# A change to a kernel

A Trainium2 kernel in raw Bass. Each change is traced through the code before it is run; then its result is given, and at the end why.

## The inputs

From the reference program:

~~~python
kernel_name = 'mk_adaln_attn_ffn_d1_seqx_r8_3fd736'
~~~

The reference program's inputs, by name, type and shape:

~~~text
x: float32 [4, 256, 256]
cond_2048: float32 [4, 256]
L0_cond_W_ih: float32 [256, 768]
L0_cond_W_hh: float32 [256, 768]
L0_cond_b_ih: float32 [768]
L0_cond_b_hh: float32 [768]
L0_attn_Wq: float32 [256, 2048]
L0_attn_bq: float32 [2048]
L0_attn_Wk: float32 [256, 2048]
L0_attn_bk: float32 [2048]
L0_attn_Wv: float32 [256, 2048]
L0_attn_bv: float32 [2048]
L0_attn_Wo: float32 [2048, 256]
L0_attn_bo: float32 [256]
L0_cond2_W_emb: float32 [256, 512]
L0_cond2_b_emb: float32 [512]
L0_cond2_g_norm: float32 [256]
L0_cond2_W_qkv: float32 [256, 768]
L0_cond2_g_q: float32 [16]
L0_cond2_g_k: float32 [16]
L0_cond2_W_out: float32 [256, 256]
L0_ffn_gate_w: float32 [16, 256]
L0_ffn_expert_gate_up: float32 [16, 352, 256]
L0_ffn_expert_down: float32 [16, 256, 176]
L0_ffn_shared_gate_up: float32 [1408, 256]
L0_ffn_shared_down: float32 [256, 704]
L0_ffn_shared_gate_vec: float32 [1, 256]
~~~

## The kernel

This version passes the check below. Parts that the changes do not touch are left out, as marked.

~~~python
from contextlib import ExitStack
import numpy as np
import concourse.bass as bass
from concourse import mybir
# ... lines 5 to 11 stand in the diff
B, T, D = 4, 256, 256
J = D // P
NT = B * T
TILES = NT // P
HALF = 512
H2, DH2 = 16, 16
TC = T // P
E, TOPK, INTER, SHARED = 16, 4, 176, 704
HID = E * INTER + SHARED
NCH = -(-HID // P)
# ... lines 22 to 29 stand in the diff
    def inc(self, instruction, by=1):
        instruction.then_inc(self.sem, by)
        self.n += by
        return self.n
def cut(place, shapes):
    views, start = [], 0
    for shape in shapes:
        n = int(np.prod(shape[1:]))
        view = place[:, start:start + n]
        views.append(view.rearrange("p (a n) -> p a n", a=shape[1]) if len(shape) == 3 else view)
        start += n
    return views
def ahead(nc, stack, tag, shapes, sems, place=None):
    tensors = cut(place, shapes.values()) if place is not None else [
        stack.enter_context(nc.sbuf_tensor(f"{n}_{tag}", s, F32)) for n, s in shapes.items()]
    held = dict(zip(shapes, tensors))
    for name in sems:
# ... lines 47 to 290 stand in the diff
        "wo": [P, 2, D + 1]},
        ("const_in", "x_in", "wkv_in0", "wkv_in1", "wo_in0", "wo_in1"))
def attention_loads(sp, dram, a, x1):
    for dst, name in ((a["mask"], "mask"), (a["ident"], "ident"), (a["bo"], "bo")):
        sp.dma_start(dst[:], dram[name]).then_inc(a["const_in"], 16)
    sp.dma_start(a["wkv"][:, 0], dram["wkv"][0]).then_inc(a["wkv_in0"], 16)
    sp.dma_start(a["wo"][:, 0], dram["wo"][0]).then_inc(a["wo_in0"], 16)
    sp.dma_start(a["wkv"][:, 1], dram["wkv"][1]).then_inc(a["wkv_in1"], 16)
    sp.dma_start(x1[:], dram["xr"]).then_inc(a["x_in"], 16)
def attention_block(nc, dram, held, wq, gruT, QT, x1, load_ahead):
    scale = float(DH1) ** -0.5
    units = H1 * B
    with ExitStack() as ctx:
        def sb(name, shape, dt=F32):
            return ctx.enter_context(nc.sbuf_tensor(name, shape, dt))
        def sem(name):
            return ctx.enter_context(nc.semaphore(name))
        mask, ident, bo, wkv, wo = held["mask"], held["ident"], held["bo"], held["wkv"], held["wo"]
        qh = sb("qh", [P, 2, B, T])
        kh = sb("kh", [P, 2, B, T])
        vh = sb("vh", [P, 2, B, TC * DH1])
        logits = sb("logits", [P, 2, 3 * P])
        probs = sb("probs", [P, 2, 3 * P])
        probsT = sb("probsT", [P, 3 * P])
        g_hi = sb("g_hi", [P, J, B, T], F32R)
        g_lo = sb("g_lo", [P, J, B, T], F32R)
        wk_hi = sb("wk_hi", [P, 2, J * P], F32R)
        wk_lo = sb("wk_lo", [P, 2, J * P], F32R)
        wo_hi = sb("wo_hi", [P, 2, D], F32R)
        wo_lo = sb("wo_lo", [P, 2, D], F32R)
        oT_hi = sb("oT_hi", [P, T], F32R)
        oT_lo = sb("oT_lo", [P, T], F32R)
        zeros = sb("zeros", [P, D])
        waiter_p = sb("waiter_p", [1, 1])
        ones = sb("ones", [1, P])
        waiter = sb("waiter", [P, 1])
        waiter_o = sb("waiter_o", [P, 1])
        rmax = sb("rmax", [P, 2, TC])
        nmax = sb("nmax", [P, 2, TC])
# ... lines 330 to 332 left out
        S = [ctx.enter_context(nc.psum_tensor(f"S{i}", [P, HALF], F32)) for i in range(2)]
# ... lines 334 to 337 left out
        q_psum, q_read = sem("q_psum_a"), sem("q_read_a")
        ones_ready, zeros_ready, g_hi_ready, g_lo_ready = (sem(n) for n in (
            "ones_ready", "zeros_ready_a", "g_hi_ready", "g_lo_ready"))
        wk_hi_written, wk_split, wo_hi_written, wo_split = (sem(n) for n in (
            "wk_hi_written", "wk_split", "wo_hi_written", "wo_split"))
        qh_ready, s_psum, k_psum, v_psum, t_psum, o_psum, op_done = (sem(n) for n in (
            "qh_ready", "s_psum", "k_psum", "v_psum", "t_psum", "o_psum", "op_done"))
        k_ready, v_ready, pT_ready, oT_hi_ready, oT_ready = (sem(n) for n in (
            "k_ready", "v_ready", "pT_ready", "oT_hi_ready", "oT_ready"))
        max_ready, nmax_ready, exp_done, rinv_ready, p_ready, x1_ready = (sem(n) for n in (
# ... lines 348 to 357 left out
        def _(sp):
            sp.wait_ge(q_read, H1 + 1)
# ... lines 360 to 374 left out
        def _(pe):
# ... lines 376 to 380 left out
            def k_unit_parts(par, b, bank):
                n = 0
                for j in range(J):
                    cols = slice(j * P, (j + 1) * P)
# ... lines 385 to 409 left out
            def left_query(n):
                place, c = H1 + (n > 0), (n - 1) % H1
                if n >= B:
                    pe.wait_ge(q_read, n - B + 1)
# ... lines 414 to 418 left out
                mm.then_inc(q_psum, 1)
# ... lines 420 to 433 left out
            pe.wait_ge(q_read, H1 + 1)
# ... lines 435 to 443 left out
            def head(i, h, par, last):
                for b in range(B):
# ... lines 446 to 475 left out
                    pe.matmul(OB[:, P:T], vh[:, par, b, DH1:2 * DH1], probsT[:, 2 * P:3 * P],
                              start=False, stop=True, skip_group_check=True).then_inc(o_psum, 1)
# ... lines 478 to 483 left out
        def _(act):
            def key(par, b, bank, n):
                act.wait_ge(k_psum, n + 1)
                nc.scalar.activation(kh[:, par, b, :], bank[:, 0:T], ACT.Identity,
                                     bias=wkv[:, par, 2 * J * P:2 * J * P + 1]).then_inc(k_ready, 1)
            def exps(n, par):
                act.wait_ge(nmax_ready, n + 1)
                for tc in range(TC):
                    c = slice(tc * P, (2 * tc + 1) * P)
                    a = nc.scalar.activation(probs[:, par, c], logits[:, par, c], ACT.Exp,
                                             bias=nmax[:, par, tc:tc + 1],
                                             accum_out=rsum[:, par, tc:tc + 1])
                a.then_inc(exp_done, 1)
            for b in range(B):
                nc.scalar.activation(g_hi[:, :, b, :], gruT[:, :, b, LEADING:],
                                     ACT.Copy).then_inc(g_hi_ready, 1)
            for b in range(B):
                key(0, b, (OB, S[1])[b % 2], b)
                for n in left_after[b]:
                    place, c = H1 + (n > 0), (n - 1) % H1
                    act.wait_ge(q_psum, n + 1)
                    nc.scalar.activation(QT[:, place, :, :, c],
                                         acc[n % B][:, 0:B * QB].rearrange("p (b t) -> p b t", b=B),
                                         ACT.Identity,
                                         bias=wq[:, c, J * P:J * P + 1]).then_inc(q_read, 1)
            exps(0, 0)
            def head(i, h, par, last):
                for b in range(B):
# ... lines 512 to 522 left out
                    nc.scalar.activation(oT_hi[:], OB[:, 0:T], ACT.Identity,
                                         bias=wo[:, par, D:D + 1]).then_inc(oT_hi_ready, 1)
            heads(act, head)
        @block.vector
        def _(dve):
            nc.vector.memset(ones[:], 1.0).then_inc(ones_ready, 1)
            nc.vector.memset(waiter[:], 0.0).then_inc(oT_ready, 1)
            nc.vector.memset(zeros[:], 0.0).then_inc(zeros_ready, 1)
            dve.wait_ge(zeros_ready, 1)
            for dst in (wo_hi[:, 1, :], wo_lo[:, 1, :], oT_hi[:], oT_lo[:]):
                nc.vector.tensor_copy(dst, zeros[:]).then_inc(zeros_ready, 1)
            for b in range(B):
                dve.wait_ge(g_hi_ready, b + 1)
                nc.vector.tensor_tensor(g_lo[:, :, b, :], gruT[:, :, b, LEADING:],
                                        g_hi[:, :, b, :].bitcast(F32),
                                        ALU.subtract).then_inc(g_lo_ready, 1)
            def value(par, b, n, bank):
                dve.wait_ge(v_psum, n + 1)
                nc.vector.tensor_copy(vh[:, par, b, :], bank[:, 0:TC * DH1]).then_inc(v_ready, 1)
# ... lines 542 to 560 left out
            def head(i, h, par, last):
                for b in range(B):
                    u = h * 4 + b
                    nxt = (b + 1) % 2
# ... lines 565 to 587 left out
        def _(pool):
            def query(h, par):
                if isinstance(h, int):
                    src = QT[:, h + 2].rearrange("p b r c -> p b (r c)")
                else:
                    src = QT[:, bass.ds(h + 2, 1)].rearrange("p o b r c -> p (o b) (r c)")
                nc.gpsimd.tensor_copy(qh[:, par], src).then_inc(qh_ready, 1)
# ... lines 595 to 640 left out
def adaln_block(nc, dram, held, x1, yT, load_ahead):
    eps, scale = 1e-6, float(DH2) ** -0.5
# ... lines 643 to 645 left out
    with ExitStack() as ctx:
        def sb(name, shape, dt=F32):
            return ctx.enter_context(nc.sbuf_tensor(name, shape, dt))
        def sem(name):
            return ctx.enter_context(nc.semaphore(name))
        wemb, bemb, gnorm, condT = held["wemb"], held["bemb"], held["gnorm"], held["condT"]
        wqkv, gqk, wout = held["wqkv"], held["gqk"], held["wout"]
        ident, parity = held["ident"], held["parity"]
# ... lines 654 to 676 left out
        bk = [ctx.enter_context(nc.psum_tensor(f"cb{i}", [P, HALF], F32)) for i in range(8)]
# ... lines 678 to 701 left out
        def _(pe):
# ... lines 703 to 719 left out
            for step in range(TILES + RUN):
                if step >= RUN and (step - RUN) % TC == 0:
# ... lines 722 to 725 left out
                    for n in range(2 * J):
# ... lines 727 to 729 left out
                        c0 = which * D + j * P
# ... lines 731 to 751 left out
            def scores(n):
                i, j, p = n // PPT, n // 4 % J, n % 4
                rows = slice(32 * p, 32 * p + 32)
# ... lines 755 to 809 left out
        def _(act):
# ... lines 811 to 818 left out
            for n in range(B * J):
                b, j = n // J, n % J
                act.wait_ge(xt_psum, n + 1)
                nc.scalar.activation(xnT[:, j, b * T:(b + 1) * T], bk[n % 4][:, 0:T], ACT.Identity,
                                     bias=emb[:, J + j, b:b + 1],
                                     scale=gain[:, j, b:b + 1]).then_inc(xt_done, 1)
            for step in range(TILES + RUN):
# ... lines 826 to 841 left out
                if step % TC == 0 and 0 < step <= TILES:
                    rows = slice(step - TC, step)
                    act.wait_ge(ss2_ready, step)
                    nc.scalar.activation(rms2[:, rows, :], ss2[:, rows, :], ACT.Sqrt, bias=epst[:],
                                         scale=1.0 / DH2).then_inc(rms2_ready, 1)
# ... lines 847 to 861 left out
        def _(dve):
            nc.vector.memset(epst[:], eps).then_inc(ss_ready, 1)
            for i in range(TILES):
                nc.vector.tensor_tensor_reduce(out=xn[:, i, :], in0=x1[:, i, :], in1=x1[:, i, :],
                                               scale=1.0, scalar=0.0, op0=ALU.mult, op1=ALU.add,
# ... lines 867 to 883 left out
            for step in range(TILES + RUN):
                if step >= RUN and (step - RUN) % TC == 0:
                    b = (step - RUN) // TC
                    for j in range(J):
                        cols = slice(b * T, (b + 1) * T)
# ... lines 889 to 901 left out
                if step < TILES:
                    dve.wait_ge(v_psum, i + 1)
                    src = bk[6 + i % 2][:, 0:D].rearrange("p (n z d) -> p n z d", z=2, d=DH2)
# ... lines 905 to 908 left out
                if normalised:
                    b, rows = step // TC - 1, slice(step - TC, step)
# ... lines 911 to 958 left out
            for n in range(4):
                m, half = n % 2, n // 2
# ... lines 961 to 999 left out
def ffn_block(nc, dram, held, x1, yT, out):
# ... lines 1001 to 1003 left out
    with ExitStack() as ctx:
        def sb(name, shape, dt=F32):
            return ctx.enter_context(nc.sbuf_tensor(name, shape, dt))
        def sem(name):
            return ctx.enter_context(nc.semaphore(name))
        gw, ident = held["gw"], held["ident"]
# ... lines 1010 to 1041 left out
        lg_psum, chain, exps, cw_ready, ct_psum, ct_done, es_done = (sem(n) for n in (
            "lg_psum", "chain", "exps", "cw_ready", "ct_psum", "ct_done", "es_done"))
        gu_ready, zeros_ready, d_ready, d_done = (sem(n) for n in (
            "gu_ready", "zeros_ready", "d_ready", "d_done"))
        hi_written, d_hi_written = sem("hi_written"), sem("d_hi_written")
        g_psum, u_psum, c_psum = (sem(n) for n in ("g_psum", "u_psum", "c_psum"))
        g_act, prod_ready, h_made, hi_ready, lo_ready = (sem(n) for n in (
            "g_act", "prod_ready", "h_made", "hi_ready", "lo_ready"))
        out_read = [sem(f"out_read{hf}") for hf in range(2)]
        t_psum, fin_ready, stored = (sem(n) for n in (
# ... lines 1052 to 1068 left out
        def _(pe):
# ... lines 1070 to 1088 left out
            def product(dst, par, c0, hf, ready):
                n = 0
                for j in range(J):
                    cols = slice((c0 + j) * P, (c0 + j + 1) * P)
                    for w, y in ((w_hi, y_hi), (w_hi, y_lo), (w_lo, y_hi)):
                        mm = pe.matmul(dst[:], w[:, par, cols], y[:, j, halves[hf]],
                                       start=(n == 0), stop=(n == 3 * J - 1))
                        n += 1
                return mm.then_inc(ready, 1)
            def summed(par, hf):
                for m in range(J):
                    cols = slice((4 + m) * P, (5 + m) * P)
# ... lines 1101 to 1130 left out
        def _(act):
            for hf in range(2):
                nc.scalar.activation(y_hi[:, :, halves[hf]], yT[:, :, halves[hf]],
                                     ACT.Copy).then_inc(y_hi_ready, 1)
# ... lines 1135 to 1137 left out
            nc.scalar.activation(es[:], lg[:, :, E], ACT.Exp, scale=-1.0).then_inc(es_done, 1)
            with act.Fori(0, NCH // 2) as i:
                for k in range(4):
# ... lines 1141 to 1146 left out
                    nc.scalar.activation(h_hi[:, k % 2, :], hT[:, k % 2, :],
                                         ACT.Copy).then_inc(hi_ready, 1)
            act.wait_ge(d_done, 2 * NCH + 3)
            for m in range(J):
                nc.scalar.activation(outT[:, m, 0:HALF], acc[2 * m][:],
                                     ACT.Copy).then_inc(out_read[0], 1)
        @block.vector
        def _(dve):
# ... lines 1155 to 1185 left out
            nc.vector.tensor_tensor(cw[:, :, 0:E], cw[:, :, 0:E],
                                    rden[:].unsqueeze(2).to_broadcast([P, TILES, E]),
                                    ALU.mult).then_inc(cw_ready, 1)
# ... lines 1189 to 1195 left out
            nc.vector.tensor_tensor(cw_parts[:, :, LO:LO + R17], cw[:], cw_hi[:].bitcast(F32),
                                    ALU.subtract).then_inc(cw_ready, 1)
            for hf in range(2):
                dve.wait_ge(y_hi_ready, hf + 1)
                nc.vector.tensor_tensor(y_lo[:, :, halves[hf]], yT[:, :, halves[hf]],
                                        y_hi[:, :, halves[hf]].bitcast(F32),
                                        ALU.subtract).then_inc(y_lo_ready, 1)
            dve.wait_ge(ct_psum, 1)
            nc.vector.tensor_copy(cwT[:, 0:HALF], GB[0:2 * LO, :]).then_inc(ct_done, 1)
            nc.vector.tensor_copy(cwT[:, HALF:NT], UB[0:2 * LO, :]).then_inc(ct_done, 1)
            with dve.Fori(0, NCH // 2) as i:
                for k in range(4):
# ... lines 1208 to 1210 left out
                    nc.vector.tensor_tensor(prod[:, k % 2, :], UB[:], act_g[:, k % 2, :],
                                            ALU.mult).then_inc(prod_ready, 1)
                    dve.wait_ge(prod_ready, u + 2)
                    dve.wait_ge(c_psum, u + 1)
                    nc.vector.tensor_tensor(hT[:, k % 2, :], CB[:], prod[:, k % 2, :],
                                            ALU.mult).then_inc(h_made, 1)
                    dve.wait_ge(hi_ready, u + 1)
                    nc.vector.tensor_tensor(h_lo[:, k % 2, :], hT[:, k % 2, :],
                                            h_hi[:, k % 2, :].bitcast(F32),
                                            ALU.subtract).then_inc(lo_ready, 1)
# ... lines 1221 to 1224 left out
            for n in range(4):
                dve.wait_ge(t_psum, n + 1)
                nc.vector.tensor_tensor(fin[:, 2 * n:2 * n + 2, :].rearrange("p i d -> p (i d)"),
                                        (GB, UB, CB, XB)[n][:],
                                        x1[:, 2 * n:2 * n + 2, :].rearrange("p i d -> p (i d)"),
                                        ALU.add).then_inc(fin_ready, 1)
        @block.gpsimd
        def _(pool):
# ... lines 1233 to 1237 left out
            nc.gpsimd.tensor_copy(w_hi[:, 1, 4 * P:6 * P], hT[:, 1, 0:D]).then_inc(zeros_ready, 1)
            nc.gpsimd.tensor_copy(w_lo[:, 1, 4 * P:6 * P], hT[:, 1, 0:D]).then_inc(zeros_ready, 1)
            with pool.Fori(0, NCH // 2) as i:
                for par in range(2):
# ... lines 1242 to 1244 left out
                    nc.gpsimd.tensor_tensor(waiter[:], wf[0:1, par, 0:1], wf[0:1, par, 0:1], ALU.add)
                    for cols, written, ready in ((slice(0, 4 * P), hi_written, gu_ready),
# ... lines 1247 to 1252 left out
                        nc.gpsimd.tensor_tensor(w_lo[:, par, cols], wf[:, par, cols],
                                                w_hi[:, par, cols].bitcast(F32),
                                                ALU.subtract).then_inc(ready, 1)
def program(nc, dram, out):
    with ExitStack() as late:
        def sb(stack, name, shape):
            return stack.enter_context(nc.sbuf_tensor(name, shape, F32))
        x1 = sb(late, "x1", [P, TILES, D])
        shared = sb(late, "shared", [P, H1 * (J * P + 1)])
        wq = shared[:].rearrange("p (h n) -> p h n", h=H1)
        adaln = adaln_buffers(nc, late, shared)
        with ExitStack() as early:
            gruT = sb(early, "gruT", [P, J, B, LEADING + T])
            QT = sb(early, "QT", [P, 2 + H1, B, QB, H1])
            attn = attention_buffers(nc, early)
            gru_block(nc, dram, wq, gruT, QT, lambda sp: attention_loads(sp, dram, attn, x1))
            attention_block(nc, dram, attn, wq, gruT, QT, x1,
                            lambda sp: adaln_loads(sp, dram, adaln))
        yT = sb(late, "yT", [P, J, NT])
        ffn = ffn_buffers(nc, late)
        adaln_block(nc, dram, adaln, x1, yT, lambda sp: ffn_loads(sp, dram, ffn))
        ffn_block(nc, dram, ffn, x1, yT, out)
def laid_out(x, cond_2048, L0_cond_W_ih, L0_cond_W_hh, L0_cond_b_ih, L0_cond_b_hh, **w):
    def rows_in(a):
        return np.ascontiguousarray(a.reshape(J, P, -1).transpose(1, 0, 2))
    def cols(a):
        return np.ascontiguousarray(a.reshape(-1, P).T)
    def heads_of(w):
        return w.reshape(J, P, H1, DH1).transpose(2, 1, 0, 3).reshape(H1, P, J * DH1)
    tri = np.where(np.tri(P, dtype=bool), 0.0, -1e30).astype(np.float32)
    d = {
        "wq": np.concatenate([heads_of(w["L0_attn_Wq"]), w["L0_attn_bq"].reshape(H1, P, 1)], 2)
        .transpose(1, 0, 2),
        "wkv": np.concatenate([heads_of(w["L0_attn_Wk"]), heads_of(w["L0_attn_Wv"]),
                               w["L0_attn_bk"].reshape(H1, P, 1)], 2),
        "wo": np.concatenate([w["L0_attn_Wo"].reshape(H1, P, D),
                              w["L0_attn_bv"].reshape(H1, P, 1)], 2),
        "bo": w["L0_attn_bo"].reshape(1, D),
        "mask": np.concatenate([tri, np.zeros((P, P), np.float32), tri], 1),
# ... lines 1292 to 1298 stand in the diff
        a = np.concatenate([gu.reshape(E * INTER, D), shared])
        return np.concatenate([a, np.zeros((NCH * P - HID, D), a.dtype)])
    def in_chunks(a):
        return a.reshape(NCH, P, J, P).transpose(0, 3, 2, 1).reshape(NCH, P, J * P)
    gu, sgu = w["L0_ffn_expert_gate_up"], w["L0_ffn_shared_gate_up"]
    down = hidden(w["L0_ffn_expert_down"].transpose(0, 2, 1), w["L0_ffn_shared_down"].T)
    owner = np.minimum(np.arange(NCH * P) // INTER, E)
    owner[HID:] = -1
    rows = np.where(np.arange(P) < 64, np.arange(P) % 32, P)
    select = (owner[None, :] == rows[:, None]).astype(np.float32)
    d.update({
        "wemb": rows_in(w["L0_cond2_W_emb"]), "bemb": cols(w["L0_cond2_b_emb"]),
        "gnorm": cols(w["L0_cond2_g_norm"]), "wqkv": rows_in(w["L0_cond2_W_qkv"]),
        "gqk": np.broadcast_to(np.concatenate([np.tile(w["L0_cond2_g_q"], H2),
                                               np.tile(w["L0_cond2_g_k"], H2)]), (P, 2 * D)),
        "wout": rows_in(w["L0_cond2_W_out"]),
        "parity": (np.arange(P)[:, None] // DH2 % 2 == np.arange(2)).astype(np.float32),
        "gw": rows_in(np.concatenate([w["L0_ffn_gate_w"], w["L0_ffn_shared_gate_vec"]]).T),
        "wf": np.concatenate([in_chunks(hidden(gu[:, :INTER], sgu[:SHARED])),
                              in_chunks(hidden(gu[:, INTER:], sgu[SHARED:])),
                              down.reshape(NCH, P, D),
                              select.reshape(P, NCH, P).transpose(1, 0, 2)], 2),
    })
    return {k: np.ascontiguousarray(a) for k, a in d.items()}
def kernel(**inputs):
    import concourse.bacc as bacc
    from concourse.bass_utils import run_bass_kernel_spmd
    arrays = laid_out(**{k: np.asarray(v) for k, v in inputs.items()})
    nc = bacc.Bacc("TRN2", target_bir_lowering=False, num_devices=1)
    dram = {n: nc.dram_tensor(f"in_{n}", a.shape, F32, kind="ExternalInput").ap()
            for n, a in arrays.items()}
    out = nc.dram_tensor("out", [NT, D], F32, kind="ExternalOutput").ap()
    program(nc, dram, out)
    result = run_bass_kernel_spmd(nc, [{f"in_{n}": a for n, a in arrays.items()}], core_ids=[0])
    return result.results[0]["out"].reshape(B, T, D)
~~~

## The check

Each version is built for the chip and then run in the instruction-level simulator with its race detector on. The run must end, and the outputs must be finite and agree with the reference within bounds. A version can fail by a data race, a semaphore race, a deadlock, NaN or inf, wrong values, a read of memory that it has not written, or a refusal by the build. The simulator fills memory that was never written with NaN and refuses most reads of bytes that still belong to an earlier tile.

## Change 1, to the kernel above

~~~diff
--- before.py
+++ after.py
@@ -5,7 +5,7 @@
 P = 128
 F32 = mybir.dt.float32
 F32R = mybir.dt.float32r
-BF16 = mybir.dt.bfloat16
+FP16 = mybir.dt.float16
 ACT = mybir.ActivationFunctionType
 ALU = mybir.AluOpType
 AX = mybir.AxisListType
@@ -22,8 +22,6 @@
 H1, DH1 = 16, 128
 QB = T // H1
 LEADING = 2 * QB
-BLOCKS = 1
-U = BLOCKS * QB
 class Count:
     def __init__(self, sem):
         self.sem, self.n = sem, 0
@@ -47,244 +45,235 @@
         held[name] = stack.enter_context(nc.semaphore(f"{name}_{tag}"))
     return held
 def gru_block(nc, dram, wq, gruT, QT, load_ahead):
+    WS, HS = 32.0, 16.0
+    GS = WS * HS
     with ExitStack() as ctx:
         def sb(name, shape, dt=F32):
             return ctx.enter_context(nc.sbuf_tensor(name, shape, dt))
         def sem(name):
             return ctx.enter_context(nc.semaphore(name))
-        xT, wih, whh, *whh_rest = cut(QT[:].rearrange("p h b t c -> p (h b t c)"),
-                                      [[P, J, NT]] + 4 * [[P, J, 3 * D]])
-        whh_part = sb("whh_part", [P, 3, J, 3 * D], BF16)
-        bias_ih = sb("bias_ih", [P, 6])
-        bias_hh = sb("bias_hh", [P, 6])
-        bias_g = sb("bias_g", [P, 4])
-        ident = sb("ident_f", [P, P])
-        identb = sb("ident_b", [P, P], BF16)
+        x0 = sb("x0", [P, J, B, QB])
+        xT = sb("xT", [P, J, B, T])
+        wih = sb("wih", [P, J, 3 * D])
+        whh = sb("whh", [P, J, 3 * D])
+        w_one = sb("w_one", [P, J, 3 * D], FP16)
+        w_two = sb("w_two", [P, J, 3 * D], FP16)
+        bias = sb("bias_rows", [P, 4 * D])
+        const = sb("const", [P, B * QB])
         condT = sb("condT", [P, J, B])
-        gates = [sb(f"gates{q}", [P, T, 24]) for q in range(3)]
-        bhn = sb("bhn", [P, 3, 8])
-        hs = sb("hs", [P, 2, 3, 16])
-        r_scan = sb("r_scan", [P, 32])
-        t_scan = sb("t_scan", [P, 32])
+        hq = sb("hq", [P, 2, 2, 16], FP16)
+        H = sb("H", [P, 2, 16])
+        r_scan = sb("r_scan", [P, 24])
+        t_scan = sb("t_scan", [P, 24])
         u_scan = sb("u_scan", [P, 16])
         nv_scan = sb("nv_scan", [P, 16])
-        r_sum = sb("r_sum", [P, 8])
         z_sum = sb("z_sum", [P, 8])
         z_gate = sb("z_gate", [P, 8])
-        bank = [ctx.enter_context(nc.psum_tensor(f"gb{i}", [P, HALF], F32)) for i in range(7)]
-        R, Z, N = bank[4:7]
-        loaded = {n: sem(f"ld_{n}") for n in ("x0", "x1", "wih", "whh", "small", "wq")}
-        gi_psum, gi_sbuf, bias_ready = sem("gi_psum"), sem("gi_sbuf"), sem("bias_ready")
-        whh_split, whh_ready = sem("whh_split"), sem("whh_ready")
-        gates_split, split_dve = sem("gates_split"), sem("split_dve")
-        r_psum, z_psum, scan_in = sem("r_psum"), sem("z_psum"), sem("scan_in")
-        r_sum_ready, z_sum_ready, z_ready = sem("r_sum_ready"), sem("z_sum_ready"), sem("z_ready")
-        npre_ready, hin_ready = sem("npre_ready"), sem("hin_ready")
+        q_bank = [ctx.enter_context(nc.psum_tensor(f"gq{i}", [P, HALF], F32)) for i in range(2)]
+        R, Z, N = [[ctx.enter_context(nc.psum_tensor(f"g{g}{i}", [P, HALF], F32))
+                    for i in range(2)] for g in "rzn"]
+        loaded = {n: sem(f"ld_{n}") for n in ("x0", "xT", "wih", "whh", "bias", "cond", "wq")}
+        bias_zero, const_ready, wih_ready = sem("bias_zero"), sem("const_ready"), sem("wih_ready")
+        x_ready, w_one_ready, w_ready = sem("x_ready"), sem("w_one_ready"), sem("w_ready")
+        cleared, started = sem("cleared"), sem("started")
+        r_psum, z_psum, n_psum = sem("r_psum"), sem("z_psum"), sem("n_psum")
+        r_ready, z_sum_ready, z_ready = sem("r_ready"), sem("z_sum_ready"), sem("z_ready")
+        u_ready, t_ready, n_ready, zh_ready = sem("u_ready"), sem("t_ready"), sem("n_ready"), sem("zh_ready")
         q_psum, q_read = sem("q_psum"), sem("q_read")
-        h_new, h_rest, h_ready, h_stored = sem("h_new"), sem("h_rest"), sem("h_ready"), sem("h_stored")
-        def high(ap):
-            return ap.bitcast(BF16)[:, 1::2]
+        h_one, h_new, h_two, h_stored = sem("h_one"), sem("h_new"), sem("h_two"), sem("h_stored")
         def part(par, q):
-            return hs[:, par, q, 1::2]
-        def part_high(par, q):
-            return hs[:, par, q, :].bitcast(BF16)[:, 3::4]
+            return hq[:, par, q, 1::2]
+        def state(par):
+            return H[:, par, 1::2]
+        def query_of(t):
+            blk, k = t // QB, t % QB
+            place, c = blk + (k > 0), (k - 1) % H1
+            return (place, c) if place >= 2 else None
+        queries = [t for t in range(T) if query_of(t)]
         block = ctx.enter_context(nc.Block())
         @block.sync
         def _(sp):
-            sp.dma_start(xT[:, :, 0:HALF], dram["xT"][:, :, 0:HALF]).then_inc(loaded["x0"], 16)
-            sp.dma_start(wih, dram["wih"]).then_inc(loaded["wih"], 16)
-            sp.dma_start(xT[:, :, HALF:NT], dram["xT"][:, :, HALF:NT]).then_inc(loaded["x1"], 16)
-            sp.dma_start(whh, dram["whh"]).then_inc(loaded["whh"], 16)
-            for dst, name in ((bias_ih, "bias_ih"), (bias_hh, "bias_hh"), (condT, "condT"),
-                              (ident, "ident")):
-                sp.dma_start(dst[:], dram[name]).then_inc(loaded["small"], 16)
+            sp.dma_start(whh[:], dram["whh"]).then_inc(loaded["whh"], 16)
+            sp.dma_start(x0[:], dram["x0"]).then_inc(loaded["x0"], 16)
+            sp.dma_start(wih[:], dram["wih"]).then_inc(loaded["wih"], 16)
+            sp.dma_start(condT[:], dram["condT"]).then_inc(loaded["cond"], 16)
+            sp.wait_ge(bias_zero, 1)
+            sp.dma_start(bias[0:2, :], dram["gru_bias"]).then_inc(loaded["bias"], 16)
+            sp.dma_start(xT[:].rearrange("p j b t -> p j (b t)"), dram["xT"]).then_inc(loaded["xT"], 16)
             sp.dma_start(wq, dram["wq"]).then_inc(loaded["wq"], 16)
             load_ahead(sp)
         @block.tensor
         def _(pe):
+            def sums_of(blk, g):
+                par, mi = blk % 2, g % 2
+                if g < 2:
+                    return R[par][:, 0:QB * 8].rearrange("p (t m b) -> p m b t", m=2, b=B)[:, mi]
+                if g < 4:
+                    return Z[par][:, 0:QB * 16].rearrange("p (t m b q) -> p m q b t", m=2, b=B, q=2)[:, mi, 0]
+                return N[par][:, 0:QB * 24].rearrange("p (t m b q) -> p m q b t", m=2, b=B, q=3)[
+                    :, mi, 2 if g < 6 else 1]
+            def inputs(blk, n):
+                g, k = places[n]
+                src = x0[:] if blk == 0 else xT[:, :, :, blk * QB:(blk + 1) * QB]
+                if k == 0:
+                    pe.matmul(sums_of(blk, g), bias[:, g * P:(g + 1) * P],
+                              const[:].rearrange("p (b t) -> p b t", b=B), start=(g in (0, 2, 4)),
+                              stop=False, skip_group_check=True)
+                else:
+                    pe.matmul(sums_of(blk, g), wih[:, k - 1, g * P:(g + 1) * P], src[:, k - 1],
+                              start=False, stop=False, skip_group_check=True)
+            places = [(g, k) for g in range(8) for k in range(3 if g < 6 else 1)]
+            pe.wait_ge(loaded["bias"], 16)
+            pe.wait_ge(const_ready, 1)
             pe.wait_ge(loaded["x0"], 16)
-            pe.wait_ge(loaded["wih"], 16)
-            for n in range(12):
-                m, half = n % 6, n // 6
-                if n == 6:
-                    pe.wait_ge(loaded["x1"], 16)
-                if n >= 4:
-                    pe.wait_ge(gi_sbuf, n - 3)
+            pe.wait_ge(wih_ready, 1)
+            for n in range(len(places)):
+                inputs(0, n)
+            def product(out, w, g, mi, par, qs):
                 for j in range(J):
-                    mm = pe.matmul(bank[n % 4][:], wih[:, j, m * P:(m + 1) * P],
-                                   xT[:, j, half * HALF:(half + 1) * HALF],
-                                   start=(j == 0), stop=(j == J - 1))
-                mm.then_inc(gi_psum, 1)
-            pe.wait_ge(split_dve, 1)
-            pe.wait_ge(whh_ready, 3)
-            pe.wait_ge(h_stored, 1)
-            pe.wait_ge(loaded["wq"], 16)
-            def queries(place, c, n):
-                pe.wait_ge(q_read, n + 1)
-                for j in range(J):
-                    src = gruT[:, j, :, bass.ds(place * QB, QB)]
-                    mm = pe.matmul(bank[(c + 1) % 2][:, 0:B * QB].rearrange("p (b t) -> p b t", b=B),
-                                   wq[:, c, j * P:(j + 1) * P], src,
-                                   start=(j == 0), stop=(j == J - 1))
-                mm.then_inc(q_psum, 1)
-            with pe.Fori(0, T // U) as i:
-                for k in range(U):
-                    t, cur = i * U + k, k % 2
-                    if k % QB == 1:
+                    rows = slice((g * 2 + mi) * P, (g * 2 + mi + 1) * P)
+                    src = hq[:, par, qs, 8 * j + 1:8 * j + 8:2]
+                    mm = pe.matmul(out, w[:, j, rows], src, start=False, stop=False,
+                                   skip_group_check=True)
+                return mm
+            for t in range(T):
+                blk, k, cur = t // QB, t % QB, t % 2
+                bp = blk % 2
+                r = R[bp][:, k * 8:(k + 1) * 8].rearrange("p (m b) -> p m b", m=2)
+                z = Z[bp][:, k * 16:(k + 1) * 16].rearrange("p (m b q) -> p m q b", m=2, q=2)
+                n = N[bp][:, k * 24:(k + 1) * 24].rearrange("p (m b q) -> p m q b", m=2, q=3)
+                if t == 0:
+                    pe.wait_ge(w_one_ready, 1)
+                    pe.wait_ge(w_ready, 1)
+                pe.wait_ge(h_one, t + 1)
+                for mi in range(J):
+                    product(r[:, mi], w_two, 0, mi, cur, 0)
+                for mi in range(J):
+                    product(r[:, mi], w_one, 0, mi, cur, 0)
+                for mi in range(J):
+                    product(z[:, mi, 0], w_two, 1, mi, cur, 0)
+                pe.wait_ge(h_two, t + 1)
+                for mi in range(J):
+                    mm = product(r[:, mi], w_one, 0, mi, cur, 1)
+                mm.then_inc(r_psum, 1)
+                for mi in range(J):
+                    mm = product(z[:, mi], w_one, 1, mi, cur, slice(0, 2))
+                mm.then_inc(z_psum, 1)
+                for mi in range(J):
+                    product(n[:, mi, 1], w_two, 2, mi, cur, 0)
+                for mi in range(J):
+                    mm = product(n[:, mi, 1::-1], w_one, 2, mi, cur, slice(0, 2))
+                mm.then_inc(n_psum, 1)
+                if t == queries[0]:
+                    pe.wait_ge(loaded["wq"], 16)
+                if query_of(t):
+                    place, c = query_of(t)
+                    m = queries.index(t)
+                    if c == 0:
                         pe.wait_ge(h_stored, t)
-                    blk = i * BLOCKS + k // QB
-                    queries(blk + (k % QB > 0), (k - 1) % H1, blk * H1 + k % QB)
-                    pe.wait_ge(z_sum_ready, t + 1)
-                    for q in range(3):
-                        for dst, c0 in ((R, 0), (Z, 8)):
-                            g = gates[q][:, bass.ds(t, 1), c0:c0 + 8].rearrange("p a b -> p (a b)")
-                            pe.matmul(dst[:, 0:24:3], identb[:], high(g), start=(q == 0),
-                                      stop=False, skip_group_check=True)
-                    pe.wait_ge(npre_ready, t + 1)
-                    for q in range(3):
-                        g = gates[q][:, bass.ds(t, 1), 16:24].rearrange("p a b -> p (a b)")
-                        pe.matmul(N[:, 3:32:4], identb[:], high(g), start=(q == 0), stop=False,
-                                  skip_group_check=True)
-                        pe.matmul(N[:, 0:32:4], identb[:], high(bhn[:, q, :]), start=False,
-                                  stop=False, skip_group_check=True)
-                    pe.wait_ge(h_ready, t + 1)
-                    for dst, width, m0, done in ((R, 3, 0, r_psum), (Z, 3, 2, z_psum),
-                                                 (N, 4, 4, scan_in)):
-                        for mi in range(J):
-                            out = dst[:, mi * B * width:(mi + 1) * B * width] \
-                                .rearrange("p (b q) -> p b q", q=width)[:, :, 0:3]
-                            for q in range(3):
-                                for j in range(J):
-                                    w = whh_part[:, q, j, (m0 + mi) * P:(m0 + mi + 1) * P]
-                                    h = hs[:, cur, :, 8 * j:8 * j + 8].bitcast(BF16)[:, :, 3::4] \
-                                        .rearrange("p q b -> p b q")
-                                    mm = pe.matmul(out, w, h, start=False, stop=False,
-                                                   skip_group_check=True)
-                        mm.then_inc(done, 1)
+                    if m >= 2:
+                        pe.wait_ge(q_read, m - 1)
+                    for j in range(J):
+                        mm = pe.matmul(q_bank[m % 2][:, 0:B * QB].rearrange("p (b t) -> p b t", b=B),
+                                       wq[:, c, j * P:(j + 1) * P],
+                                       gruT[:, j, :, place * QB:(place + 1) * QB],
+                                       start=(j == 0), stop=(j == J - 1))
+                    mm.then_inc(q_psum, 1)
+                if blk + 1 < T // QB:
+                    if t == 0:
+                        pe.wait_ge(loaded["xT"], 16)
+                    for i in range(k * len(places) // QB, (k + 1) * len(places) // QB):
+                        inputs(blk + 1, i)
         @block.scalar
         def _(act):
-            act.wait_ge(bias_ready, 1)
-            for n in range(12):
-                m, half = n % 6, n // 6
-                gate, mi = m // 2, m % 2
-                act.wait_ge(gi_psum, n + 1)
-                c0 = gate * 8 + mi * B + half * 2
-                out = gates[0][:, :, c0:c0 + 2].rearrange("p t b -> p b t")
-                bias = bias_g[:, m:m + 1] if gate < 2 else bias_ih[:, m:m + 1]
-                nc.scalar.activation(out, bank[n % 4][:].rearrange("p (b t) -> p b t", b=2),
-                                     ACT.Identity, bias=bias).then_inc(gi_sbuf, 1)
-            def query(place, c, n):
-                act.wait_ge(q_psum, n + 1)
-                dst = QT[:, bass.ds(place, 1)].rearrange("p o b t c -> p (o b) t c")
-                nc.scalar.activation(dst[:, :, :, c],
-                                     bank[(c + 1) % 2][:, 0:B * QB].rearrange("p (b t) -> p b t", b=B),
-                                     ACT.Identity, bias=wq[:, c, J * P:J * P + 1]) \
-                                         .then_inc(q_read, 1)
-            with act.Fori(0, T // U) as i:
-                for k in range(U):
-                    t = i * U + k
-                    act.wait_ge(r_sum_ready, t + 1)
-                    nc.scalar.activation(r_scan[:, 3::4], r_sum[:], ACT.Sigmoid) \
-                        .then_inc(scan_in, 1)
-                    act.wait_ge(z_sum_ready, t + 2)
-                    nc.scalar.activation(z_gate[:], z_sum[:], ACT.Sigmoid).then_inc(z_ready, 1)
-                    nc.scalar.activation(u_scan[:, 1::2], z_sum[:], ACT.Sigmoid, scale=-1.0)
-                    act.wait_ge(npre_ready, t + 2)
-                    nc.scalar.activation(nv_scan[:, 0::2], t_scan[:, 3::4],
-                                         ACT.Tanh).then_inc(hin_ready, 1)
-                    blk = i * BLOCKS + k // QB
-                    query(blk + (k % QB > 0), (k - 1) % H1, blk * H1 + k % QB)
+            act.wait_ge(loaded["whh"], 16)
+            nc.scalar.activation(w_one[:].rearrange("p j n -> p (j n)"),
+                                 whh[:].rearrange("p j n -> p (j n)"), ACT.Copy,
+                                 scale=WS).then_inc(w_one_ready, 1)
+            for t in range(T):
+                bp, k = t // QB % 2, t % QB
+                if t == 0:
+                    act.wait_ge(cleared, 4)
+                act.wait_ge(r_psum, t + 1)
+                nc.scalar.activation(r_scan[:, 2::3], R[bp][:, k * 8:(k + 1) * 8], ACT.Sigmoid,
+                                     scale=1.0 / GS).then_inc(r_ready, 1)
+                act.wait_ge(z_sum_ready, t + 1)
+                nc.scalar.activation(z_gate[:], z_sum[:], ACT.Sigmoid,
+                                     scale=1.0 / GS).then_inc(z_ready, 1)
+                act.wait_ge(t_ready, t + 1)
+                nc.scalar.activation(nv_scan[:, 0::2], t_scan[:, 2::3], ACT.Tanh,
+                                     scale=1.0 / GS).then_inc(n_ready, 1)
+                if query_of(t):
+                    place, c = query_of(t)
+                    m = queries.index(t)
+                    act.wait_ge(q_psum, m + 1)
+                    nc.scalar.activation(QT[:, place, :, :, c],
+                                         q_bank[m % 2][:, 0:B * QB].rearrange("p (b t) -> p b t", b=B),
+                                         ACT.Identity, bias=wq[:, c, J * P:J * P + 1]) \
+                                             .then_inc(q_read, 1)
         @block.vector
         def _(dve):
-            dve.wait_ge(loaded["small"], 64)
-            nc.vector.tensor_tensor(bias_g[:], bias_ih[:, 0:4], bias_hh[:, 0:4],
-                                    ALU.add).then_inc(bias_ready, 1)
-            nc.vector.memset(r_scan[:], 0.0).then_inc(bias_ready, 1)
-            nc.vector.memset(u_scan[:], 0.0).then_inc(bias_ready, 1)
-            nc.vector.memset(hs[:], 0.0).then_inc(bias_ready, 1)
-            dve.wait_ge(bias_ready, 4)
-            nc.vector.memset(r_scan[:, 1::4], 1.0).then_inc(bias_ready, 1)
-            nc.vector.memset(r_scan[:, 2::4], 1.0).then_inc(bias_ready, 1)
-            nc.vector.tensor_copy(identb[:], ident[:]).then_inc(bias_ready, 1)
-            nc.vector.memset(bhn[:], 0.0).then_inc(bias_ready, 1)
-            dve.wait_ge(bias_ready, 8)
-            for mi in range(J):
-                nc.vector.tensor_scalar(bhn[:, 0, mi * B:(mi + 1) * B], bhn[:, 0, mi * B:(mi + 1) * B],
-                                        bias_hh[:, 4 + mi:5 + mi], None,
-                                        ALU.add).then_inc(bias_ready, 1)
-            nc.vector.tensor_copy(part(0, 0), condT[:].rearrange("p j b -> p (j b)")) \
-                .then_inc(bias_ready, 1)
-            dve.wait_ge(bias_ready, 11)
-            dve.wait_ge(loaded["whh"], 16)
-            src = whh.rearrange("p j n -> p (j n)")
-            for q in range(2):
-                rest = whh_rest[q].rearrange("p j n -> p (j n)")
-                nc.vector.tensor_tensor(rest, src, high(src), ALU.subtract).then_inc(whh_split, 1)
-                dve.wait_ge(whh_split, q + 1)
-                nc.vector.tensor_tensor(bhn[:, q + 1, :], bhn[:, q, :], high(bhn[:, q, :]),
-                                        ALU.subtract).then_inc(bias_ready, 1)
-                nc.vector.tensor_tensor(part(0, q + 1), part(0, q), part_high(0, q),
-                                        ALU.subtract).then_inc(bias_ready, 1)
-                dve.wait_ge(bias_ready, 13 + 2 * q)
-                src = rest
-            for n in range(12):
-                dve.wait_ge(gi_sbuf, n + 1)
-                m, half = n % 6, n // 6
-                c0 = m // 2 * 8 + m % 2 * B + half * 2
-                for q in range(2):
-                    a = gates[q][:, :, c0:c0 + 2]
-                    nc.vector.tensor_tensor(gates[q + 1][:, :, c0:c0 + 2], a,
-                                            a.bitcast(BF16)[:, :, 1::2],
-                                            ALU.subtract).then_inc(gates_split, 1)
-                    dve.wait_ge(gates_split, 2 * n + q + 1)
-            nc.vector.memset(bias_g[:], 0.0).then_inc(q_read, 2)
-            nc.vector.memset(t_scan[:], 0.0).then_inc(npre_ready, 1)
-            nc.vector.memset(r_sum[:], 0.0).then_inc(z_sum_ready, 1)
-            nc.vector.memset(z_sum[:], 0.0).then_inc(h_ready, 1)
-            nc.vector.memset(nv_scan[:], 0.0).then_inc(split_dve, 1)
-            with dve.Fori(0, T // U) as i:
-                for k in range(U):
-                    t, cur = i * U + k, k % 2
-                    nxt = 1 - cur
-                    dve.wait_ge(r_psum, t + 1)
-                    nc.vector.tensor_reduce(r_sum[:], R[:, 0:24].rearrange("p (m q) -> p m q", q=3),
-                                            AX.X, ALU.add).then_inc(r_sum_ready, 1)
-                    dve.wait_ge(z_psum, t + 1)
-                    nc.vector.tensor_reduce(z_sum[:], Z[:, 0:24].rearrange("p (m q) -> p m q", q=3),
-                                            AX.X, ALU.add).then_inc(z_sum_ready, 1)
-                    dve.wait_ge(scan_in, 2 * t + 2)
-                    nc.vector.tensor_tensor_scan(t_scan[:], r_scan[:], N[:, 0:32], 0.0, ALU.mult,
-                                                 ALU.add).then_inc(npre_ready, 1)
-                    dve.wait_ge(z_ready, t + 1)
-                    nc.vector.tensor_tensor(nv_scan[:, 1::2], z_gate[:], part(cur, 0),
-                                            ALU.mult).then_inc(hin_ready, 1)
-                    dve.wait_ge(h_stored, t + 1)
-                    dve.wait_ge(hin_ready, 2 * t + 2)
-                    nc.vector.tensor_tensor_scan(hs[:, nxt, 0, :], u_scan[:], nv_scan[:], 0.0,
-                                                 ALU.mult, ALU.add).then_inc(h_new, 1)
-                    dve.wait_ge(h_new, t + 1)
-                    nc.vector.tensor_tensor(part(nxt, 1), part(nxt, 0), part_high(nxt, 0),
-                                            ALU.subtract).then_inc(h_rest, 1)
-                    dve.wait_ge(h_rest, t + 1)
-                    nc.vector.tensor_tensor(part(nxt, 2), part(nxt, 1), part_high(nxt, 1),
-                                            ALU.subtract).then_inc(h_ready, 1)
+            nc.vector.memset(const[:], GS).then_inc(const_ready, 1)
+            nc.vector.memset(r_scan[:], 0.0).then_inc(cleared, 1)
+            nc.vector.memset(u_scan[:], 0.0).then_inc(cleared, 1)
+            nc.vector.memset(hq[:], 0.0).then_inc(cleared, 1)
+            dve.wait_ge(cleared, 3)
+            nc.vector.memset(r_scan[:, 1::3], 1.0).then_inc(cleared, 1)
+            dve.wait_ge(loaded["cond"], 16)
+            first = condT[:].rearrange("p j b -> p (j b)")
+            nc.vector.tensor_scalar(part(0, 0), first, HS, None, ALU.mult).then_inc(h_one, 1)
+            nc.vector.tensor_scalar(state(0), first, HS, None, ALU.mult).then_inc(started, 1)
+            dve.wait_ge(h_one, 1)
+            dve.wait_ge(started, 1)
+            nc.vector.tensor_tensor(part(0, 1), state(0), part(0, 0), ALU.subtract) \
+                .then_inc(h_two, 1)
+            dve.wait_ge(loaded["wih"], 16)
+            flat = wih[:].rearrange("p j n -> p (j n)")
+            nc.vector.tensor_scalar(flat, flat, GS, None, ALU.mult).then_inc(wih_ready, 1)
+            dve.wait_ge(w_one_ready, 1)
+            nc.vector.scalar_tensor_tensor(out=w_two[:].rearrange("p j n -> p (j n)"),
+                                           in0=whh[:].rearrange("p j n -> p (j n)"), scalar=WS,
+                                           in1=w_one[:].rearrange("p j n -> p (j n)"),
+                                           op0=ALU.mult, op1=ALU.subtract).then_inc(w_ready, 1)
+            for t in range(T):
+                bp, k, cur = t // QB % 2, t % QB, t % 2
+                nxt = 1 - cur
+                dve.wait_ge(z_psum, t + 1)
+                nc.vector.tensor_reduce(z_sum[:], Z[bp][:, k * 16:(k + 1) * 16]
+                                        .rearrange("p (m q) -> p m q", q=2),
+                                        AX.X, ALU.add).then_inc(z_sum_ready, 1)
+                dve.wait_ge(r_ready, t + 1)
+                dve.wait_ge(n_psum, t + 1)
+                nc.vector.tensor_tensor_scan(t_scan[:], r_scan[:], N[bp][:, k * 24:(k + 1) * 24], 0.0,
+                                             ALU.mult, ALU.add).then_inc(t_ready, 1)
+                dve.wait_ge(z_ready, t + 1)
+                nc.vector.tensor_tensor(nv_scan[:, 1::2], z_gate[:], state(cur),
+                                        ALU.mult).then_inc(zh_ready, 1)
+                dve.wait_ge(h_stored, t + 1)
+                dve.wait_ge(zh_ready, t + 1)
+                dve.wait_ge(u_ready, t + 1)
+                dve.wait_ge(n_ready, t + 1)
+                nc.vector.tensor_tensor_scan(hq[:, nxt, 0, :], u_scan[:], nv_scan[:], 0.0,
+                                             ALU.mult, ALU.add).then_inc(h_one, 1)
+                nc.vector.tensor_tensor_scan(H[:, nxt, :], u_scan[:], nv_scan[:], 0.0,
+                                             ALU.mult, ALU.add).then_inc(h_new, 1)
+                dve.wait_ge(h_one, t + 2)
+                dve.wait_ge(h_new, t + 1)
+                nc.vector.tensor_tensor(part(nxt, 1), state(nxt), part(nxt, 0), ALU.subtract) \
+                    .then_inc(h_two, 1)
         @block.gpsimd
         def _(pool):
+            nc.gpsimd.memset(bias[:], 0.0).then_inc(bias_zero, 1)
             nc.gpsimd.memset(gruT[:, :, :, 0:LEADING], 0.0).then_inc(h_stored, 1)
-            pool.wait_ge(loaded["whh"], 16)
-            for q, src in enumerate((whh, *whh_rest)):
-                if q:
-                    pool.wait_ge(whh_split, q)
-                nc.gpsimd.tensor_copy(whh_part[:, q].rearrange("p j n -> p (j n)"),
-                                      high(src.rearrange("p j n -> p (j n)"))) \
-                                          .then_inc(whh_ready, 1)
-            with pool.Fori(0, T // U) as i:
-                for k in range(U):
-                    t, nxt = i * U + k, 1 - k % 2
-                    pool.wait_ge(h_new, t + 1)
-                    nc.gpsimd.tensor_copy(
-                        gruT[:, :, :, bass.ds(t + LEADING, 1)].rearrange("p j b o -> p (j b o)"),
-                        part(nxt, 0)).then_inc(h_stored, 1)
+            for t in range(T):
+                nxt = 1 - t % 2
+                pool.wait_ge(z_ready, t + 1)
+                nc.gpsimd.tensor_scalar(u_scan[:, 1::2], z_gate[:], -HS, HS, ALU.mult,
+                                        ALU.add).then_inc(u_ready, 1)
+                pool.wait_ge(h_new, t + 1)
+                nc.gpsimd.tensor_scalar(
+                    gruT[:, :, :, LEADING + t].rearrange("p j b -> p (j b)"),
+                    state(nxt), 1.0 / HS, 0.0, ALU.mult, ALU.add).then_inc(h_stored, 1)
 def attention_buffers(nc, stack):
     return ahead(nc, stack, "attn", {
         "mask": [P, 3 * P], "ident": [P, P], "bo": [1, D], "wkv": [P, 2, 2 * J * P + 1],
@@ -1292,7 +1281,9 @@
         "xr": np.ascontiguousarray(x.reshape(TILES, P, D).transpose(1, 0, 2)),
         "xT": rows_in(x.reshape(NT, D).T),
         "wih": rows_in(L0_cond_W_ih), "whh": rows_in(L0_cond_W_hh),
-        "bias_ih": cols(L0_cond_b_ih), "bias_hh": cols(L0_cond_b_hh),
+        "x0": x.transpose(2, 0, 1)[:, :, 0:QB].reshape(J, P, B, QB).transpose(1, 0, 2, 3),
+        "gru_bias": np.stack([np.concatenate([L0_cond_b_ih, L0_cond_b_hh[2 * D:]]),
+                              np.concatenate([L0_cond_b_hh[:2 * D], np.zeros(2 * D, np.float32)])]),
         "condT": rows_in(cond_2048.T), "ident": np.eye(P, dtype=np.float32),
     }
     def hidden(gu, shared):
~~~

### Trace

1. Hunks, in order.
 - BF16 becomes FP16, and the constants `BLOCKS` and `U` go.
 - `gru_block` is rewritten. The three-way bf16 split of weights, state and gates is replaced by a two-way scaled fp16 split (`w_one`, `w_two`, `hq`), with fp32 state in `H`. `x0`, `xT`, `wih` and `whh` get their own SBUF instead of being cut from `QT`. PSUM becomes `q_bank` x2 and R, Z, N x2. `Fori` becomes a Python loop of T=256 steps. Many of the semaphores are new.
 - `laid_out` gains `x0` and `gru_bias` and drops `bias_ih` and `bias_hh`.

2. Space. PSUM has 2 + 3*2 = 8 tensors of [P, 512] fp32, one 2 KiB bank each, which is all 8 banks. The largest slice is N at 16*24 = 384 columns. In SBUF, `gates` (73,728 bytes) and `whh_part` (9,216) leave. The additions are `xT` 8,192, `wih` and `whh` 12,288, `w_one` and `w_two` 6,144, `bias` 4,096 and about 1.5 KiB more. The phase shrinks.

3. Host arrays. `x0` is (D,B,T) cut to 16 times, reshaped (J,P,B,QB) and transposed to [P,J,B,QB], which matches the tile. `gru_bias` row 0 is 768+256 = 1024 and row 1 is 512+512 = 1024, matching `bias[0:2, :]` with 4*D = 1024. Rows 2 to 127 of `bias` are zeroed by Pool, and `sp.wait_ge(bias_zero, 1)` puts the DMA after that. PE waits `loaded["bias"]`.

4. Input sums. `places` has 6*3+2 = 20 entries. For g=0..3 the bias product gives GS*(b_ih+b_hh); g=4,5 gives b_in at q=2; g=6,7 gives b_hn at q=1. `wih` is scaled in place by GS after its DMA, and `wih_ready` gates PE. Does a start clear something live? Starts occur at g=0, 2, 4 with k=0, one per bank. A `first_mm` matmul clears only the bits of its own bank, as the Trainium skill's PSUM page states, and later matmuls overwrite where the bit is clear. The second row block (mi=1), Z's q=1 and N's q=0 therefore start by overwriting, then j=1 adds. Nothing live is cleared, since R, Z and N sit in separate banks.

5. Bank reuse. At step t = 16*blk + k, PE issues `inputs(blk + 1, i)` for i from k*20//16. k=0 gives i=0, k=7 gives 8..9, k=15 gives 18..19, so all 20 are issued before the next block. They write parity 1-bp, last read at step 16*blk-1. At step 16*blk PE has already passed `pe.wait_ge(h_one, t + 1)`. That count needs DVE past its Z reduce and N scan of the previous step, and past `n_ready`, which ACT issues after its R read; `t_ready` also needed `r_ready`. All readers of the old bank are finished. Within a step, ACT reads R[bp] while PE has moved on to Z and N, and DVE reads Z[bp] while PE writes N[bp]; these are different banks. The collision question closes on these waits.

6. The recurrence. N per (m,b) has q0 = w1*h2, q1 = w2*h1 + w1*h1 + b_hn, q2 = input. `r_scan` holds 0,1,r, so the scan yields q0, then q0+q1, then r*(q0+q1)+q2 at `2::3`. Tanh with 1/GS is the right n. `u_scan` is 0 and HS*(1-z); `nv_scan` is n and z*HS*h; the odd results are HS*h'. Pool divides by HS into `gruT`. The 1/GS scales on R and Z agree with WS*HS = 512.

7. Precision. fp16 plus an fp16 remainder carries roughly 22 bits, and only w2*h2 is omitted. The scale 32 lifts weight remainders away from the subnormal floor, and 16 does so for the state. Values such as 16*h stay far below the fp16 maximum. No wrong-value path appears.

8. Hazards on `hq` and `H`. At t=0 DVE writes `hq[:,1]`, at t=1 `hq[:,0]`. PE read `hq[nxt]` at t-1, and DVE's `n_psum` wait for t+1 covers that, since matmuls complete in program order. `H[nxt]` was last read by Pool at t-2; `dve.wait_ge(h_stored, t + 1)` counts the leading memset plus stores 0..t-1. At t=255 that is 256. Both are ordered.

9. Small buffers. `z_gate` is rewritten by ACT after `z_sum_ready` t+1, which DVE issues after waiting `zh_ready` and `u_ready` of t-1, so both readers are done. `u_scan` is written by Pool after `z_ready`; the previous scans ended, because DVE waits `h_one` t+2 and `h_new` t+1 before continuing. `nv_scan` even entries wait on `t_ready`, later than those waits. `r_scan` waits `r_psum`, downstream of the earlier scan. `t_scan` is rewritten only after `n_ready` of t-1. Could ACT or Pool write before the memsets? `act.wait_ge(cleared, 4)` holds ACT, and Pool waits on `z_ready` behind it. Unwritten reads: `nv_scan` is filled on both halves, and only odd entries of `H` and of `hq` part 1 are read.

10. Start of the state. `h_one` reaches 1 from the conditioned initial state and `h_two` 1 from the remainder, after waits on `h_one` and `started`. PE at t=0 waits 1 and 1, as well as `w_one_ready` and `w_ready`. Each semaphore has one incrementing engine or one DMA, so no wait can be met by mixed sources.

11. Queries. t=17 gives place 2, c=0; t=32 gives place 2, c=15; t=255 gives place 16, c=14. The attention code's `left_query` begins at place 16, c=15. At c=0, t=17, `h_stored` 17 means memset plus stores 0..15, and place 2 reads columns 32..47, exactly times 0..15. A later case, t=33, needs times 16..31 and waits 33 likewise. PE waits `q_read` m-1 before reusing a bank. Places 0 and 1 are no longer written, and the printed reader uses `h + 2`.

12. Deadlock. PE at t needs only step t-1 results, plus stores through t-2 and query reads through m-2. ACT waits on `q_psum` last in the step, after issuing n. DVE needs `h_stored` t+1, which needs `h_new` t from the previous step. The loop advances; after t=255 nothing waits for a 257th step.

13. Legality. Pool touches only SBUF. `gruT[..., LEADING + t]` merges j and b because j steps 4*288 and b steps 288. The slice `n[:, mi, 1::-1]` is two elements with a negative step; its source is [2,4], so shapes agree. The Trainium skill does not say whether the builder takes this slice. The same holds for a scan whose output is fp16. Neither page nor printed line forbids them, so they remain residual risks, not findings. Uses of `BF16`, `U` or `BLOCKS` in left-out lines cannot be seen.

14. Weighing. No fault follows from the printed lines. The riskiest new access is PE's early filling of the other-parity banks, closed by `pe.wait_ge(h_one, t + 1)`; next is the rewrite of `H[nxt]`, closed by the `h_stored` wait. The forecast is that the version should pass, with the reversed slice and the fp16 scan output as the remaining build risk.

Verdict before the run: it passes the check (chance of passing: 77 in 100).

### Result

The version passed the check. It also gave the right result on a Trainium2 chip.

## Why change 1 passed

A near version failed with a data race:

~~~text
RaceCondition: Single-core race (core 0)
READ(shared) without proper synchronization with prior op WRITE(shared) that updates ld_wq to 16, but this READ only waited on ld_wq >= 0. The prior op is SDMA packets on HWDGE queue of SP (qSPDynamicHW) engines 0,1,2,3,4,5,6,7,8,9,10,11,12,13,14,15 (#6 on engine 0).
Prior Instruction I-59 :  SP DMACopy out=[dt.float32@shared_set:[[4112, 128], [1, 4112]]] in=[dt.float32@in_wq_set:[[4112, 128], [1, 4112]]] queue=qSPDynamicHW mode=Copy oob_is_err=True cce_op=AluOpType.bypass single_packet=False ant_dge_precooked=True  update:S[ld_wq]+=16
[cut]
~~~

From that version to this one (the hunks that bear on the fault; 2 others are left out):

~~~diff
--- before.py
+++ after.py
@@ -149,22 +148,22 @@
                 pe.wait_ge(h_one, t + 1)
                 for mi in range(J):
-                    product(r[:, mi], w_two, 0, mi, 0, cur, 0)
+                    product(r[:, mi], w_two, 0, mi, cur, 0)
                 for mi in range(J):
-                    product(r[:, mi], w_one, 0, mi, 0, cur, 0)
+                    product(r[:, mi], w_one, 0, mi, cur, 0)
                 for mi in range(J):
-                    product(z[:, mi, 0], w_two, 1, mi, 0, cur, 0)
+                    product(z[:, mi, 0], w_two, 1, mi, cur, 0)
                 pe.wait_ge(h_two, t + 1)
                 for mi in range(J):
-                    mm = product(r[:, mi], w_one, 0, mi, 1, cur, 1)
+                    mm = product(r[:, mi], w_one, 0, mi, cur, 1)
                 mm.then_inc(r_psum, 1)
                 for mi in range(J):
-                    mm = product(z[:, mi], w_one, 1, mi, 2, cur, slice(0, 2))
+                    mm = product(z[:, mi], w_one, 1, mi, cur, slice(0, 2))
                 mm.then_inc(z_psum, 1)
                 for mi in range(J):
-                    product(n[:, mi, 1], w_two, 2, mi, 0, cur, 0)
+                    product(n[:, mi, 1], w_two, 2, mi, cur, 0)
                 for mi in range(J):
-                    mm = product(n[:, mi, 1::-1], w_one, 2, mi, 2, cur, slice(0, 2))
+                    mm = product(n[:, mi, 1::-1], w_one, 2, mi, cur, slice(0, 2))
                 mm.then_inc(n_psum, 1)
-                if t == 2 * QB:
+                if t == queries[0]:
                     pe.wait_ge(loaded["wq"], 16)
                 if query_of(t):
~~~

The easiest place to break was PE's first read of `wq`, which shares storage with `shared` and is filled by SP's last DMA before `load_ahead`. `query_of` accepts a step once `place >= 2`. t=16 gives place 1, so it yields nothing; t=17 gives place 2, c=0. Hence `queries[0]` is 17, and `if t == queries[0]:` puts `pe.wait_ge(loaded["wq"], 16)` ahead of the first query matmul. ACT's `wq` bias read follows through `q_psum`.

The near version tested `t == 2 * QB`, which is 32. Its queries at t=17 to 31, fifteen of them, read `wq` with no wait for the load. The message matches: a READ of `shared` that waited only on `ld_wq >= 0`, against the `I-59` DMA that updates `ld_wq` to 16. The reading instruction is cut, so the t=17 matmul is only the likely reader. Besides that test, the printed hunk only drops one argument from each `product` call, and those calls are given `w_one` or `w_two`, not `wq`; the two other hunks are not printed.

The deciding rule comes from the message and the DMA page: the full increment of 16, waited on before the read, shows that the data has landed, and a smaller count does not.

The trace in hindsight. The forecast was right. The bank, recurrence and buffer steps support it, but the `wq` load was never checked, although step 11 found t=17 as the first query.

Step 12 is false: "PE at t needs only step t-1 results, plus stores through t-2 and query reads through m-2". PE also waits for `loaded["wq"]` at t=17, and at t=0 for `loaded["xT"]`, `w_one_ready` and `w_ready`.

Step 8 is false: "was last read by Pool at t-2". DVE reads that half at t-1 as `state(cur)`; `dve.wait_ge(zh_ready, t + 1)` covers it.

The result settles step 13's doubts about the reversed slice, the fp16 scan output and names in left-out lines.

To carry over. When a query schedule is shifted or its early places are dropped, compute the first step that actually reads a DMA-loaded buffer, and check that a full-count wait that covers that load falls at or before it on the reading engine, or reaches that engine through another engine's later signal that it waits for.
